# A change to a kernel

A Trainium2 kernel in raw Bass. Each change is traced through the code before it is run; then its result is given, and at the end why.

## The inputs

From the reference program:

~~~python
kernel_name = 'mk_adaln_attn_ffn_d1_seqx_r8_0d0b8c'
~~~

The reference program's inputs, by name, type and shape:

~~~text
x: float32 [64, 32, 512]
itok_B_0_15: int32 [64]
condB_codebook: float32 [64]
L0_cond_weights: float32 [16, 32, 32]
L0_attn_Wq: float32 [512, 4096]
L0_attn_bq: float32 [4096]
L0_attn_Wk: float32 [512, 4096]
L0_attn_bk: float32 [4096]
L0_attn_Wv: float32 [512, 4096]
L0_attn_bv: float32 [4096]
L0_attn_Wo: float32 [4096, 512]
L0_attn_bo: float32 [512]
L0_attn_gq: float32 [4096]
L0_attn_gk: float32 [4096]
L0_cond2_weight: float32 [512, 512]
L0_cond2_scale_log: float32 [512, 4, 1]
L0_cond2_lora_A: float32 [64, 512]
L0_cond2_lora_B: float32 [512, 64]
L0_ffn_A: float32 [8, 16, 512]
L0_ffn_B: float32 [8, 512, 16]
L0_ffn_Wr: float32 [8, 512]
L0_ffn_br: float32 [8]
~~~

## The kernel

This version passes the check below. Parts that the changes do not touch are left out, as marked.

~~~python
from contextlib import ExitStack
import concourse.bass as bass
from concourse import mybir
F32 = mybir.dt.float32
F32R = mybir.dt.float32r
I32 = mybir.dt.int32
ALU = mybir.AluOpType
ACT = mybir.ActivationFunctionType
AX = mybir.AxisListType.X
P = 128
B, C, D = 64, 32, 512
KI = D // P
# ... lines 13 to 18 left out
CH = TC * P
H = 32
DH = 128
INNER = H * DH
S16 = 16
NP = H // 2
# ... lines 25 to 27 left out
RANK = 64
# ... lines 29 to 34 left out
BIG = 3.0e38
MAGIC = 12582912.0
LOG2E = 1.4426950408889634
LN2_HI, LN2_LO = 0.693359375, -2.12194440e-4
TAYLOR = [1 / 5040, 1 / 720, 1 / 120, 1 / 24, 1 / 6, 1 / 2, 1.0]
N_QK = 2 * H
N_V = 32
N_ST = N_QK + N_V
QUADS = 8
STEPS = NCH * NP
# ... lines 45 to 63 stand in the diff
    v_spill = nc.dram_tensor("v_spill", (NP, NT, P, 2 * DH), F32, kind="Internal").ap()
    with ExitStack() as ctx:
        def sb(name, shape, dt=F32):
            return ctx.enter_context(nc.sbuf_tensor(name, shape, dt))
        def sem(name):
            return ctx.enter_context(nc.semaphore(name))
        vec = sb("vec", [P, H, 5])
        ident = sb("ident", [P, P])
        ones = sb("ones", [P, C])
        rqk = sb("rqk", [P, NT * C])
# ... lines 74 to 97 left out
        qreg = sb("qreg", [P, 4096])
# ... lines 99 to 109 left out
        with ExitStack() as mem_b:
            wo_main = mem_b.enter_context(nc.sbuf_tensor("wo_main", [P, 14, 2, 1024], F32R))
            ot = mem_b.enter_context(nc.sbuf_tensor("ot", [P, 2, 2, 2, CH], F32R))
            wo_tail = mem_b.enter_context(nc.sbuf_tensor("wo_tail", [P, 2, 2, 1024], F32R))
        mixw = qreg[:, 0:2048].rearrange("p (t n) -> p t n", t=NT)
        cw = qreg[0:S16, 2048:3072]
        idx_f = qreg[0:S16, 3072:3136]
        onehot = qreg[0:S16, 3136:3200]
        row_f = qreg[0:S16, 3200:3201]
# ... lines 119 to 121 left out
        tt = ({j: sqst[:, j, :] for j in (1, 2, 3, 4)},
              {j: qreg[:, 1536 + j * 512:2048 + j * 512] for j in (1, 2, 3, 4)})
# ... lines 124 to 129 left out
        qv = (qreg[:, 0:1024], accr[:, 0:1024])
        update = (qreg[:, 1024:2048], accr[:, 2048:3072])
        qf = (qreg[:, 2048:3072], accr[:, 1024:2048])
        qm = qreg[:, 3072:4096]
        la = (qreg[0:RANK, 3072:3584], accr[0:RANK, 3072:3584])
        lbt = (qreg[0:RANK, 3584:4096], accr[0:RANK, 3584:4096])
        s_v = qreg[:, 0:2048]
# ... lines 137 to 141 left out
        pt = qreg[:, 0:2048].rearrange("p (a h t n) -> p a h t n", a=2, h=2, t=TC)
        vb_first = qreg[:, 3072:4096].rearrange("p (t n) -> p t n", t=TC)
# ... lines 144 to 154 left out
        rl = qreg[:, 2048:2048 + TC * LR].rearrange("p (t n) -> p t n", t=TC)
        low_s = qreg[:, 2624:3136].rearrange("p (t n) -> p t n", t=TC)
        low_t = qreg[:, 3136:3648]
        def wo_slot(p):
            return wo_main[:, p] if p < 14 else wo_tail[:, p - 14]
        bank = [ctx.enter_context(nc.psum_tensor(f"bank{i}", [P, 512], F32)) for i in range(8)]
        def bank_a(s):
            return bank[4 - 4 * (s % 2)]
        def bank_b(s):
            return bank[5 - 4 * (s % 2)]
        def bank_c(s):
            return bank[6 - 4 * (s % 2)]
        def values(b):
            return vb_first if b in (1, 3) else vb[b % 2]
        def pv_bank(b, r):
            return bank[4 + 2 * (b % 2) + r]
# ... lines 171 to 174 left out
        def mix_bank(g, r):
            return bank[4 * (g == 1) + r]
        def mix_block(q, j):
            src = bank[0][q * C:(q + 1) * C, :].rearrange("p (m t j) -> p j t m", m=C // NB, j=NB)[:, j]
# ... lines 179 to 183 left out
        ld_quant = [sem("ld_quant0"), sem("ld_quant1")]
# ... lines 185 to 187 left out
        ld_vraw = [sem("ld_vraw0"), sem("ld_vraw1")]
# ... lines 189 to 218 left out
        scored = sem("scored")
# ... lines 220 to 225 left out
        v_lo = {j: sem(f"v{j}_lo") for j in range(1, 8)}
        sv_added = {g: sem(f"sv{g}_added") for g in (1, 2, 3, 4)}
# ... lines 228 to 230 left out
        w_eff_done = sem("w_eff_done")
        stat_done = sem("stat_done")
# ... lines 233 to 235 left out
        pt_zero = sem("pt_zero")
# ... lines 237 to 272 left out
        def sq_slot(count):
            return sqst[:, (count - 1 - SQ_DIRECT) % 3, :]
# ... lines 275 to 280 left out
        def _(sp):
# ... lines 282 to 300 left out
            sp.dma_start(qv[0], w2[:, 0:1024]).then_inc(ld_quant[0], 16)
            sp.dma_start(la[0], lora_a).then_inc(ld_quant[0], 16)
            sp.dma_start(lbt[0], lora_bt).then_inc(ld_quant[0], 16)
            def load_v_raw(g, half):
                if g == 0 and half == 0:
                    sp.wait_ge(w_lo[1], H)
                    sp.wait_ge(w_lo[4], H)
                    sp.wait_ge(s_added[3], H)
                    sp.wait_ge(s_added[4], H)
                elif g == 0:
                    for k in (6, 7, 3):
                        sp.wait_ge(w_lo[k], H)
                elif half == 0:
                    sp.wait_ge(v_lo[1], g)
                    sp.wait_ge(v_lo[2], g)
                    sp.wait_ge(sv_added[4], g)
                else:
                    sp.wait_ge(v_lo[4], g)
                    sp.wait_ge(sv_added[4], g)
                sp.dma_start(wraw[:, half * 1024:(half + 1) * 1024], wv_in[g][:, half * 1024:(half + 1) * 1024])\
                  .then_inc(ld_vraw[half], 16)
            for s in range(1, N_QK):
                if s % 2 == 1 and (s + 3) // 2 < H:
# ... lines 324 to 331 left out
            sp.wait_ge(kept, H)
            sp.dma_start(spill[H - 1], stage).then_inc(spilled, 16)
# ... lines 334 to 346 left out
            def load_v(b):
                if b >= 2:
                    sp.wait_ge(pv_done, b - 1)
                c, p = b // NP, b % NP
# ... lines 351 to 356 left out
            for s in range(N_QK, N_ST):
                u = s - N_QK
                if s == N_ST - 5:
                    for j in (1, 2):
                        sp.wait_ge(v_lo[j], QUADS)
                    sp.wait_ge(sv_added[4], QUADS)
                    sp.wait_ge(spilled, 16 * H)
                    load_scores(0)
                if s == N_ST - 4:
                    sp.wait_ge(v_lo[4], QUADS)
                    load_scores(1)
                    sp.wait_ge(rqk_ready, 1)
                    for c in (11, 12, 21, 22):
                        sp.wait_ge(v_stored[c], 16 * 8)
                    load_v(0)
                    load_wo(0)
                if s == N_ST - 2:
                    sp.wait_ge(w_eff_done, 2)
                    load_v(1)
                    load_wo(1)
# ... lines 377 to 382 stand in the diff
                    load_v(2)
                store_v(s, 21, c21_done)
                if s == N_ST - 1:
# ... lines 386 to 396 stand in the diff
            load_scores(2)
            load_wo(3)
            sp.wait_ge(a1_kept, N_ST)
            sp.wait_ge(c11_done, N_ST)
            sp.wait_ge(c22_done, N_ST)
            sp.wait_ge(c12_done, N_ST)
            sp.dma_start(awr_sb, awr).then_inc(ld_awr, 16)
            def load_res(c):
                if c == 0:
                    sp.wait_ge(low_raw, 2)
                elif c == 1:
                    sp.wait_ge(wo_lo, NP)
# ... lines 409 to 414 left out
            for b in range(2, STEPS, 2):
                c, p = b // NP, b % NP
# ... lines 417 to 425 left out
                if b + 2 < NP:
# ... lines 427 to 442 left out
        def _(pe):
            def warm_up(count):
                for _ in range(count):
                    pe.matmul(bank[7][:, 0:P], rqk[:, 0:P], rqk[:, 0:P], start=True, stop=True)
# ... lines 447 to 450 left out
            for m in range(C // NB):
                ins = pe.matmul(bank[0][:, m * B:(m + 1) * B], cw[:, m * P:(m + 1) * P], onehot, start=True, stop=True)
# ... lines 453 to 465 left out
            def lora(ob):
                pe.matmul(bank[7 if ob % 2 else 3][:, :], lbt[ob // 2][:, ob * P:(ob + 1) * P], la[ob // 2],
                          start=True, stop=True).then_inc(lora_done, 1)
            def product(s, j, dst, first):
# ... lines 470 to 478 left out
                else:
                    for tp in range(2):
                        t = 2 * ((s - N_QK) % 4) + tp
                        for kt in range(2):
                            for xpart, lo in ((xs_hi, 0), (xs_hi, 1), (xs_lo, 0)):
                                col = (WV_LO if lo else WV)[j] + kt * 256
# ... lines 485 to 489 left out
            def weights(s, j):
# ... lines 491 to 493 left out
                elif s % 4 == 0:
                    pe.wait_ge(v_lo[j], quad(s) + 1)
            def p1(s):
# ... lines 497 to 500 left out
                elif s <= N_QK + 1:
# ... lines 502 to 543 left out
            def scores(h):
                dst = bank[3 + 4 * (h % 2)]
# ... lines 546 to 562 left out
                ins.then_inc(scored, 1)
            def norm_sums():
                pe.wait_ge(acc_done, N_SQ - SQ_DIRECT)
                pe.wait_ge(kept, H)
                for t in range(NT):
                    for j in range(NB):
                        cols = slice(t * P + j * C, t * P + (j + 1) * C)
                        pe.matmul(bank[3][j * C:(j + 1) * C, t:t + 1], acc[:, 0, cols], ones[:, 0:1], start=True, stop=True)
                for j in range(NB):
                    keys = acc[:, 1, :].rearrange("p (t n) -> p t n", t=NT)[:, :, j * C:(j + 1) * C]
                    ins = pe.matmul(bank[7][j * C:(j + 1) * C, :].rearrange("p (t k) -> p t k", t=NT), ones[:, 0:C], keys,
                                    start=True, stop=True)
                ins.then_inc(stat_done, 1)
# ... lines 576 to 581 left out
            for s in range(N_QK):
# ... lines 583 to 596 left out
                if s in (3, 4):
                    pe.wait_ge(ld_quant[0], 48)
# ... lines 599 to 602 left out
            def pv(b):
                pe.wait_ge(ld_v[b % 2], 16 * (b // 2 + 1))
                pe.wait_ge(pt_ready, b + 1)
                c, p = b // NP, b % NP
                if b >= 2:
                    pe.wait_ge(o_lo, 2 * b - 2)
                elif b == 0:
                    pe.wait_ge(c21_done, N_ST - 1)
                    pe.wait_ge(c12_done, N_ST - 1)
                else:
                    pe.wait_ge(c11_done, N_ST - 1)
# ... lines 614 to 627 left out
                                out = pv_bank(b, r)[d * 64:(d + 1) * 64, (h * TC + t) * 64:(h * TC + t + 1) * 64]
                                ins = pe.matmul(out, values(b)[rows, t, h * DH + d * 64:h * DH + (d + 1) * 64],
                                                pt[rows, b % 2, h, t, r * 64:(r + 1) * 64], start=True, stop=True)
                ins.then_inc(pv_done, 1)
            p5(N_QK)
            p6(N_QK)
            scores(H - 1)
            for s in range(N_QK, N_ST):
                if s > N_QK:
                    p6(s)
# ... lines 638 to 644 stand in the diff
                    pe.wait_ge(var_ready, 2)
                    lora(2)
                    lora(3)
                p7(s)
                if s + 1 < N_ST:
                    p2(s + 1)
                else:
                    pv(0)
                    pv(1)
                p4(s)
                p3(s)
            def project_out(b, outputs=range(KI)):
                c, p = b // NP, b % NP
# ... lines 658 to 660 left out
                for i in outputs:
                    if b == 0:
                        pe.wait_ge((c21_done, c12_done, c11_done, lora_used)[i], 4 if i == 3 else N_ST)
                    elif p == 0:
                        pe.wait_ge(res_done, KI * (c - 1) + i + 1)
                    k = 0
                    for h in range(2):
                        col = h * D + i * P
                        for wpart, opart in ((0, 0), (0, 1), (1, 0)):
                            ins = pe.matmul(bank[i][:, :], wo_slot(p)[:, wpart, col:col + P], ot[:, b % 2, opart, h, :],
                                            start=(p == 0 and k == 0), stop=(p == NP - 1 and k == 5))
                            k += 1
                    if p == NP - 1:
                        ins.then_inc(o_sum, 1)
                    elif i == outputs[-1]:
                        ins.then_inc(o_done, 1)
            def low_product(half):
                pe.wait_ge(w_eff_done, 2)
                pe.wait_ge(ld_awr, 16)
                for i in (2 * half, 2 * half + 1):
                    for ob in range(KI):
                        at = (ob % 2) * D + i * P
                        ins = pe.matmul(bank[4 + half][:, (i % 2) * LR:(i % 2 + 1) * LR], qf[ob // 2][:, at:at + P],
                                        awr_sb[:, ob, :], start=(ob == 0), stop=(ob == KI - 1))
                ins.then_inc(low_raw, 1)
            def job_bank(c, k):
                return bank[(7, 4, 5, 6, 7, 4, 5)[k] if c == NCH - 1 else (4, 5, 4, 4, 5, 4, 5)[k]]
# ... lines 688 to 719 left out
            for b in range(2, STEPS, 2):
                c, p = b // NP, b % NP
# ... lines 722 to 725 left out
                if b == 4:
                    low_product(0)
                    low_product(1)
                if c >= 1:
                    if p == 2:
                        low_rank(c - 1, 0)
                        low_rank(c - 1, 1)
                    if p == 6:
                        transpose_low(c - 1)
                    if p in (8, 10):
# ... lines 736 to 744 stand in the diff
        def _(act):
            act.dma_start(idx_i[:, :], cond_idx).then_inc(ld_cond, 16)
            act.dma_start(cb[:, :], codebook).then_inc(ld_code, 16)
            act.dma_start(sl[:, :], scale_log).then_inc(ld_code, 16)
            act.dma_start(vec[:, :, :], vecs).then_inc(ld_vec, 16)
            act.wait_ge(const_done, 1)
            act.activation(qn[:, 0:1], ones[:, 0:1], ACT.Copy)
            def split_qk(g, h):
                col, n, src = {1: (0, 512, 0), 6: (1024, 512, 1024), 7: (2048, 256, 1536), 3: (2560, 256, 1792),
                               4: (3072 + 512 * (h % 2), 256, 768)}[g]
# ... lines 755 to 761 left out
                elif h >= 1:
                    act.wait_ge(p_done[{1: 2, 6: 5, 7: 7, 3: 3}[g]], 2 * h)
                act.activation(wa[:, col:col + n], wraw[:, src:src + n], ACT.Copy).then_inc(w_hi[g], 1)
            def split_v(j, q):
                if j in (1, 2):
                    act.wait_ge(ld_vraw[0], 16 * (q + 1))
                elif j == 4:
                    act.wait_ge(ld_vraw[1], 16 * (q + 1))
                else:
                    act.wait_ge(sv_added[{6: 2, 5: 1, 7: 3, 3: 4}[j]], q + 1)
                if q >= 1:
                    act.wait_ge(p_done[j], N_QK + 4 * q)
                elif j == 1:
                    act.wait_ge(p_done[2], N_QK)
                elif j == 2:
                    act.wait_ge(p_done[4], N_QK - 2)
# ... lines 778 to 783 stand in the diff
                act.activation(wv[:, WV[j]:WV[j] + 512], v_raw[j], ACT.Copy).then_inc(v_hi[j], 1)
            act.wait_ge(mix_zero, 1)
            act.wait_ge(mix_raw, 1)
            for q in (2, 3):
                for j in range(NB):
                    dst, src = mix_block(q, j)
                    act.activation(dst, src, ACT.Copy).then_inc(mix_done, 1)
            def x_blocks(g):
                n, kt = g // 2, g % 2
                cols = slice(n * CH, (n + 1) * CH)
                act.wait_ge(mixed, 4 * g + 1)
                act.activation(xs_hi[:, 0, kt, cols], mix_bank(g, 0)[:, :], ACT.Copy).then_inc(x_act, 1)
# ... lines 796 to 798 left out
                act.activation(b12[g % 2], mix_bank(g, 1)[:, :], ACT.Copy).then_inc(x_act, 1)
                act.wait_ge(mixed, 4 * g + 3)
                act.activation(xs_hi[:, 2, kt, cols], mix_bank(g, 2)[:, :], ACT.Copy).then_inc(x_act, 1)
                act.wait_ge(mixed, 4 * g + 4)
                act.activation(xs_hi[:, 1, kt, cols], mix_bank(g, 3)[:, :], ACT.Copy).then_inc(x_act, 1)
            def x_differences(g):
                n, kt = g // 2, g % 2
                cols = slice(n * CH, (n + 1) * CH)
                for j, slot, made in ((1, 5, 2), (3, 7, 4), (2, 6, 5), (4, 4, 7)):
                    act.wait_ge(x_dve, 7 * g + made)
                    act.activation(xs_hi[:, slot - 1, kt, cols], tt[g % 2][j], ACT.Copy).then_inc(t_hi, 1)
            def keep_a1(s):
# ... lines 811 to 813 left out
                if s < N_QK:
                    act.activation(a1, bank_a(s)[:, :], ACT.Identity, bias=vec[:, s // 2, 0:1], scale=1.0).then_inc(a1_kept, 1)
                else:
                    act.activation(a1, bank_a(s)[:, :], ACT.Copy).then_inc(a1_kept, 1)
            def keep_a2(s):
# ... lines 819 to 821 left out
                if s < N_QK:
                    act.activation(a2[s % 2], bank_a(s)[:, :], ACT.Identity, bias=vec[:, s // 2, 0:1], scale=1.0).then_inc(a2_kept, 1)
                else:
                    act.activation(a2[s % 2], bank_a(s)[:, :], ACT.Copy).then_inc(a2_kept, 1)
            def keep_a3(s):
# ... lines 827 to 829 left out
                if s < N_QK:
                    act.activation(a3, bank_a(s)[:, :], ACT.Identity, bias=vec[:, s // 2, 1:2], scale=1.0).then_inc(a3_kept, 1)
                else:
                    act.activation(a3, bank_a(s)[:, :], ACT.Copy).then_inc(a3_kept, 1)
            def square(count, kind, n, src, bias):
                if count <= SQ_DIRECT:
                    dst = acc_of(kind, n)
                else:
                    if count > SQ_DIRECT + 3:
                        act.wait_ge(acc_done, count - SQ_DIRECT - 3)
                    dst = sq_slot(count)
                if bias is None:
                    act.activation(dst, src, ACT.Square).then_inc(sq_ready, 1)
                else:
                    act.activation(dst, src, ACT.Square, bias=bias, scale=1.0).then_inc(sq_ready, 1)
            def gain(name, s, ready):
                q = blk[name, s % (3 if name == "q_lo" else 2)]
                act.activation(q, q, ACT.Copy, scale=vec[:, s // 2, 3:4]).then_inc(ready, 1)
# ... lines 848 to 864 left out
            for s in range(N_QK):
# ... lines 866 to 873 left out
                act.wait_ge(c11_done, s + 1)
                square(sq_q_lo(s), 0, s % 2, blk["q_lo", s % 3], None)
                gain("q_lo", s, gq_lo)
                h = s // 2
                if s % 2 == 1 and h + 1 < H:
                    split_qk(6, h + 1)
                elif s % 2 == 0 and s >= 2:
                    split_qk(3, h)
                keep_a3(s)
                if s % 2 == 1 and h + 1 < H:
# ... lines 884 to 889 stand in the diff
                if s % 2 == 0 and s >= 2 and h + 1 < H:
                    split_qk(1, h + 1)
                act.wait_ge(p_done[4], s + 1)
                act.activation(blk["k_lo", s % 2], bank_a(s)[:, :], ACT.Identity, bias=vec[:, h, 1:2], scale=1.0)\
                   .then_inc(c21_done, 1)
                square(sq_k_lo(s), 1, s % 2, bank_a(s)[:, :], vec[:, h, 1:2])
                if s == 0:
                    split_qk(4, 1)
                    split_qk(1, 1)
                elif s % 2 == 1:
                    if h + 2 < H:
                        split_qk(4, h + 2)
                if s == N_QK - 2:
                    split_v(1, 0)
                    split_v(2, 0)
# ... lines 905 to 907 left out
            def split_o(p):
                act.wait_ge(ld_wo[p % 2], 16 * (p // 2 + 1))
                if p == 0:
                    act.wait_ge(p_done[1], N_ST)
                elif p == 1:
                    act.wait_ge(p_done[2], N_ST)
                elif p == 2:
                    act.wait_ge(p_done[3], N_ST)
                elif p == 14:
                    act.wait_ge(v_stored[11], 16 * N_V)
                    act.wait_ge(v_stored[22], 16 * N_V)
                act.activation(wo_slot(p)[:, 0, :], wo_raw[p % 2], ACT.Copy).then_inc(wo_hi, 1)
            def out_hi(b, r):
                act.wait_ge(pv_done, b + 1)
                if r == 0 and b >= 2:
                    if (b - 2) % NP == NP - 1:
                        act.wait_ge(o_sum, KI * ((b - 2) // NP + 1))
                    else:
                        act.wait_ge(o_done, b - 1 - (b - 2) // NP)
                for h in range(2):
# ... lines 928 to 948 stand in the diff
                if s + 1 < N_ST:
                    keep_a1(s + 1)
                if r == 2 and q + 1 < QUADS:
                    split_v(1, q + 1)
                keep_a3(s)
                if r == 3 and q + 1 < QUADS:
                    split_v(7, q + 1)
                if r == 2 and q + 1 < QUADS:
                    split_v(2, q + 1)
                if s == N_ST - 1:
                    for b in range(2):
                        out_hi(b, 0)
                        out_hi(b, 1)
                act.wait_ge(p_done[4], s + 1)
                if s == N_QK:
                    act.wait_ge(acc_done, N_SQ - SQ_DIRECT)
                else:
                    act.wait_ge(v_stored[21], 16 * (s - N_QK))
# ... lines 967 to 972 stand in the diff
                    act.wait_ge(var_ready, 1)
                    act.activation(qn[:, :], qv1n[:, :], ACT.Sqrt).then_inc(std_ready, 1)
                    act.wait_ge(var_ready, 2)
                    act.activation(kn, kv, ACT.Sqrt).then_inc(std_ready, 1)
            def low_keep(half):
                act.wait_ge(low_raw, half + 1)
                act.activation(lowmat[:, 2 * half:2 * half + 2, :], bank[4 + half][:, 0:2 * LR].rearrange("p (i n) -> p i n", i=2),
                               ACT.Copy).then_inc(low_ready, 1)
            def expert_exp(c):
                act.wait_ge(logit_shift, c + 1)
                act.activation(lex, lex, ACT.Exp).then_inc(logit_exp, 1)
            def keep_lowt(c):
# ... lines 985 to 987 left out
                act.activation(low_t, bank[5 if c == NCH - 1 else 4][:, :], ACT.Copy).then_inc(lowt_done, 1)
# ... lines 989 to 991 left out
            for b in range(2, STEPS, 2):
                c, p = b // NP, b % NP
                out_hi(b, 0)
                out_hi(b, 1)
                if b + 1 < NP:
# ... lines 997 to 1002 left out
                if b + 2 < NP:
# ... lines 1004 to 1013 left out
        def _(pool):
            pool.memset(rqk[:, 0:P], 1.0).then_inc(warm_ready, 1)
            pool.iota(row_i[:, :], pattern=[[0, 1]], base=0, channel_multiplier=1).then_inc(iota_done, 1)
            pool.memset(ones[:, :], 1.0).then_inc(const_done, 1)
# ... lines 1018 to 1022 left out
            def add_qk(k, h):
                a11, a12, a21, a22 = (wraw[:, i * 256:(i + 1) * 256] for i in range(4))
                s2, s1, s3, s4 = (wraw[:, 1024 + i * 256:1280 + i * 256] for i in range(4))
                if k == 1:
# ... lines 1027 to 1029 left out
                    pool.tensor_tensor(s1, a21, a22, ALU.add).then_inc(s_added[1], 1)
                if k == 2:
                    pool.wait_ge(s_added[1], h + 1)
                    pool.tensor_tensor(s2, s1, a11, ALU.subtract).then_inc(s_added[2], 1)
                if k == 3:
                    if h >= 1:
                        pool.wait_ge(w_lo[7], h)
                    pool.tensor_tensor(s3, a11, a21, ALU.subtract).then_inc(s_added[3], 1)
                if k == 4:
                    pool.wait_ge(s_added[2], h + 1)
# ... lines 1040 to 1061 stand in the diff
                n, kt = g // 2, g % 2
                cols = slice(n * CH, (n + 1) * CH)
                for i, (j, slot) in enumerate(((1, 5), (3, 7), (2, 6), (4, 4))):
                    pool.wait_ge(t_hi, 4 * g + i + 1)
                    pool.tensor_tensor(xs_lo[:, slot - 1, kt, cols], tt[g % 2][j], xs_hi[:, slot - 1, kt, cols].bitcast(F32),
                                       ALU.subtract).then_inc(t_lo, 1)
            def add_square(count, kind, n):
                if count <= SQ_DIRECT:
                    return
                pool.wait_ge(sq_ready, count)
                if count > SQ_DIRECT + 8:
                    pool.wait_ge(acc_done, count - SQ_DIRECT - 8)
                a = acc_of(kind, n)
                pool.tensor_tensor(a, a, sq_slot(count), ALU.add).then_inc(acc_done, 1)
            for g in range(4):
                t_low(g)
            for s in range(N_QK):
# ... lines 1079 to 1086 stand in the diff
                    add_qk(3, 1)
                if s % 2 == 0 and s // 2 + 1 < H:
                    add_qk(4, s // 2 + 1)
                add_square(sq_k_hi(s), 1, s % 2 + 2)
                add_square(sq_k_lo(s), 1, s % 2)
                if s % 2 == 1 and (s + 3) // 2 < H:
                    for k in (1, 2, 3):
                        add_qk(k, (s + 3) // 2)
            add_square(sq_q_hi(N_QK - 1), 0, (N_QK - 1) % 2 + 2)
            def low_v(j, q):
                pool.wait_ge(v_hi[j], q + 1)
                pool.tensor_tensor(wv[:, WV_LO[j]:WV_LO[j] + 512], v_raw[j], wv[:, WV[j]:WV[j] + 512].bitcast(F32),
                                   ALU.subtract).then_inc(v_lo[j], 1)
            def scale_scores(q):
                pool.wait_ge(ld_sc[q % 2], 16 * (q // 2 + 1))
                c = q // 4
                v = sc[q % 2].rearrange("p (h n) -> p h n", h=8)
                keys = rqk[:, c * TC * C:(c + 1) * TC * C].unsqueeze(1).broadcast_to([P, 8, TC * C])
                pool.tensor_tensor(v, v, keys, ALU.mult).then_inc(sm_scaled, 1)
            def normalise(q):
                pool.wait_ge(sm_rinv, q + 1)
                v = sc[q % 2].rearrange("p (m k) -> p m k", k=C)
                pool.tensor_tensor(v, v, rinv[:, :].unsqueeze(2).broadcast_to([P, C, C]), ALU.mult).then_inc(p_ready, 1)
            for q in range(1, QUADS):
# ... lines 1111 to 1119 stand in the diff
            normalise(0)
            def low_o(p):
                pool.wait_ge(wo_hi, p + 1)
                pool.tensor_tensor(wo_slot(p)[:, 1, :], wo_raw[p % 2], wo_slot(p)[:, 0, :].bitcast(F32), ALU.subtract)\
                    .then_inc(wo_lo, 1)
            low_o(0)
            low_o(1)
            normalise(1)
            low_o(2)
            for b in range(2, STEPS, 2):
                if b % 4 == 2 and b // 4 + 2 < NG:
                    scale_scores(b // 4 + 2)
                if b + 1 < NP:
                    low_o(b + 1)
                if b + 2 < NP:
# ... lines 1135 to 1138 left out
        def _(dve):
# ... lines 1140 to 1146 left out
            link(dve.tensor_copy(idx_f, idx_i[:, :]))
            link(dve.tensor_copy(row_f, row_i[:, :]))
            dve.tensor_scalar(onehot, idx_f, row_f, None, ALU.is_equal).then_inc(onehot_done, 1)
            def low_qk(g, h):
                col, n, src = {1: (0, 512, 0), 6: (1024, 512, 1024), 7: (2048, 256, 1536), 3: (2560, 256, 1792),
                               4: (3072 + 512 * (h % 2), 256, 768)}[g]
                dve.wait_ge(w_hi[g], h + 1)
                dve.tensor_tensor(wa[:, col + n:col + 2 * n], wraw[:, src:src + n], wa[:, col:col + n].bitcast(F32),
                                  ALU.subtract).then_inc(w_lo[g], 1)
            def low_v(j):
# ... lines 1157 to 1162 stand in the diff
                dve.wait_ge(ld_code, 32)
                link(dve.tensor_reduce(cbmax[:, 0:1], cb[:, :], AX, ALU.max, apply_absolute_value=True))
                link(dve.tensor_scalar(cbmax[:, 0:1], cbmax[:, 0:1], 1e-8, None, ALU.max))
                link(dve.reciprocal(cbmax[:, 1:2], cbmax[:, 0:1]))
                link(dve.tensor_scalar(cb[:, :], cb[:, :], cbmax[:, 1:2], None, ALU.mult))
                link(dve.tensor_tensor(step[:, 0:NCODE - 1], cb[:, 1:NCODE], cb[:, 0:NCODE - 1], ALU.subtract))
                link(dve.tensor_tensor(thr_t[:, 0:NCODE - 1], cb[:, 1:NCODE], cb[:, 0:NCODE - 1], ALU.add))
                link(dve.memset(thr[:, 0:1], -BIG))
                link(dve.memset(thr[:, NCODE:NCODE + 1], BIG))
                link(dve.tensor_scalar(thr[:, 1:NCODE], thr_t[:, 0:NCODE - 1], 0.5, None, ALU.mult))
# ... lines 1173 to 1178 left out
            def code_scales():
                link(dve.tensor_scalar(sl[:, :], sl[:, :], 88.0, -87.0, ALU.min, ALU.max))
                link(dve.tensor_scalar(ek[:, :], sl[:, :], LOG2E, MAGIC, ALU.mult, ALU.add))
                link(dve.tensor_scalar(ek[:, :], ek[:, :], MAGIC, None, ALU.subtract))
                link(dve.scalar_tensor_tensor(out=er[:, :], in0=ek[:, :], scalar=-LN2_HI, in1=sl[:, :], op0=ALU.mult, op1=ALU.add))
                link(dve.scalar_tensor_tensor(out=er[:, :], in0=ek[:, :], scalar=-LN2_LO, in1=er[:, :], op0=ALU.mult, op1=ALU.add))
                link(dve.tensor_scalar(ep[:, :], er[:, :], TAYLOR[0], None, ALU.mult))
                for coef in TAYLOR[1:]:
                    link(dve.scalar_tensor_tensor(out=ep[:, :], in0=ep[:, :], scalar=coef, in1=er[:, :], op0=ALU.add, op1=ALU.mult))
                link(dve.tensor_scalar(ep[:, :], ep[:, :], 1.0, None, ALU.add))
                link(dve.tensor_scalar(ek[:, :], ek[:, :], 127.0, 8388608.0, ALU.add, ALU.mult))
# ... lines 1190 to 1201 left out
            def x_blocks(g):
# ... lines 1203 to 1205 left out
                def low(slot, src):
                    dve.tensor_tensor(xs_lo[:, slot - 1, kt, cols], src, xs_hi[:, slot - 1, kt, cols].bitcast(F32),
                                      ALU.subtract).then_inc(x_dve, 1)
# ... lines 1209 to 1214 left out
                dve.tensor_tensor(diff[1], b12[g % 2], m11, ALU.subtract).then_inc(x_dve, 1)
                dve.wait_ge(x_act, 4 * g + 3)
                low(3, m22)
                dve.tensor_tensor(diff[3], m22, b12[g % 2], ALU.subtract).then_inc(x_dve, 1)
                dve.wait_ge(x_dve, 7 * g + 2)
                dve.tensor_tensor(diff[2], m22, diff[1], ALU.subtract).then_inc(x_dve, 1)
# ... lines 1221 to 1223 left out
                dve.tensor_tensor(diff[4], m21, diff[2], ALU.subtract).then_inc(x_dve, 1)
            def normalised(ob):
                half, at = ob // 2, slice((ob % 2) * D, (ob % 2 + 1) * D)
                rows, kept = qv[half][:, at], update[half][:, at]
                dve.wait_ge(lora_done, ob + 1)
                dve.tensor_scalar(kept, bank[7 if ob % 2 else 3][:, :], LORA_SCALE, None, ALU.mult).then_inc(lora_used, 1)
                dve.wait_ge(lora_used, ob + 1)
                link(dve.tensor_tensor(rows, rows, kept, ALU.add))
                v = rows.rearrange("p (g n) -> p g n", g=G)
                link(dve.tensor_tensor(v, v, grec[:, ob * G:(ob + 1) * G].unsqueeze(2).broadcast_to([P, G, P]), ALU.mult))
            def first_level(half):
                link(dve.tensor_scalar(qf[half], qv[half], 0.0, cb[:, 0:1], ALU.mult, ALU.add))
            def level(half, t):
                link(dve.tensor_scalar(qm, qv[half], thr[:, t + 1:t + 2], step[:, t:t + 1], ALU.is_gt, ALU.mult))
                link(dve.tensor_tensor(qf[half], qf[half], qm, ALU.add))
            def straight_through(half):
                link(dve.tensor_tensor(qf[half], qf[half], qv[half], ALU.subtract))
                link(dve.tensor_tensor(qf[half], qf[half], qv[half], ALU.add))
            def effective(half):
                v = qf[half].rearrange("p (m n) -> p m n", n=P)
                scales = gscale[:, 8 * half:8 * half + 8].unsqueeze(2).broadcast_to([P, 8, P])
                link(dve.tensor_tensor(v, v, scales, ALU.mult))
                dve.tensor_tensor(qf[half], qf[half], update[half], ALU.add).then_inc(w_eff_done, 1)
            def keep_scores(h):
                dve.wait_ge(scored, h + 1)
# ... lines 1249 to 1252 left out
                dve.tensor_copy(stage, bank[3 + 4 * (h % 2)][:, :]).then_inc(kept, 1)
            def block_11(s):
# ... lines 1255 to 1260 left out
                else:
                    dst = v_out[11]
                    if s == N_QK:
                        dve.wait_ge(scored, H)
                    else:
                        dve.wait_ge(v_stored[11], 16 * (s - N_QK))
                dve.tensor_tensor(dst, bank_c(s)[:, :], a1, ALU.add).then_inc(c11_done, 1)
            def block_22(s):
                dve.wait_ge(p_done[5], s + 1)
                dve.wait_ge(a3_kept, s + 1)
                if s < N_QK:
                    dst = blk["k_hi", s % 2]
                    if s % 2 == 0:
                        dve.wait_ge(scored, s // 2)
# ... lines 1275 to 1278 left out
                dve.tensor_tensor(dst, bank_b(s)[:, :], a3, ALU.add).then_inc(c22_done, 1)
            def block_12(s):
# ... lines 1281 to 1290 left out
                dve.tensor_tensor(dst, bank_b(s)[:, :], a2[s % 2], ALU.add).then_inc(c12_done, 1)
# ... lines 1292 to 1302 left out
            for s in range(N_QK):
# ... lines 1304 to 1315 left out
                if s % 2 == 1 and h + 1 < H:
                    low_qk(6, h + 1)
                elif s % 2 == 0 and s >= 2:
                    low_qk(3, h)
                if s == N_QK - 1:
                    low_v(1)
                    low_v(2)
# ... lines 1323 to 1325 left out
                if s % 2 == 1 and h + 1 < H:
# ... lines 1327 to 1335 left out
                if levels_qk(s) == 2:
                    level(0, taken)
                    taken += 1
                if s == N_QK - 1:
                    low_v(5)
                if s == 0:
                    low_qk(4, 1)
                    low_qk(1, 1)
                elif s % 2 == 1:
                    if h + 2 < H:
# ... lines 1346 to 1358 stand in the diff
            def root_step(a, y, z):
                link(dve.tensor_tensor(z, y, y, ALU.mult))
                link(dve.scalar_tensor_tensor(out=z, in0=z, scalar=-0.5, in1=a, op0=ALU.mult, op1=ALU.mult))
                link(dve.scalar_tensor_tensor(out=y, in0=z, scalar=1.5, in1=y, op0=ALU.add, op1=ALU.mult))
            def variances():
                dve.wait_ge(stat_done, 1)
                dve.wait_ge(spilled, 16 * H)
                dve.tensor_scalar(qv1n[:, :], bank[3][:, 0:NT], 1.0 / INNER, EPS, ALU.mult, ALU.add).then_inc(var_ready, 1)
                dve.tensor_scalar(kv, bank[7][:, :], 1.0 / INNER, EPS, ALU.mult, ALU.add).then_inc(var_ready, 1)
            def norms():
# ... lines 1369 to 1373 left out
            def key_norms():
                root_step(kv, kn, kn2)
                dve.tensor_tensor(rqk[:, :].rearrange("p (t k) -> p t k", k=C), kn.rearrange("p (t k) -> p t k", k=C),
                                  qn[:, :].unsqueeze(2).broadcast_to([P, NT, C]), ALU.mult).then_inc(rqk_ready, 1)
            def shift(q):
# ... lines 1379 to 1381 left out
                dve.tensor_tensor(v, v, mx[:, :].unsqueeze(2).broadcast_to([P, C, C]), ALU.subtract).then_inc(sm_shift, 1)
            def invert(q):
# ... lines 1384 to 1387 left out
                link(dve.tensor_reduce(rsum[:, :], v, AX, ALU.add))
                dve.reciprocal(rinv[:, :], rsum[:, :]).then_inc(sm_rinv, 1)
            def transpose_p(b):
# ... lines 1391 to 1394 left out
                else:
                    dve.wait_ge(pt_zero, 1)
# ... lines 1397 to 1401 left out
            def out_lo(b, r):
                dve.wait_ge(o_hi, 2 * b + r + 1)
                for h in range(2):
                    ins = dve.scalar_tensor_tensor(out=ot_part(ot[:, b % 2, 1, h, :], r), in0=pv_part(b, r, h),
                                                   scalar=vec[:, 2 * (b % NP) + h, 2:3],
                                                   in1=ot_part(ot[:, b % 2, 0, h, :].bitcast(F32), r),
                                                   op0=ALU.add, op1=ALU.subtract)
                ins.then_inc(o_lo, 1)
            taken = 0
            for s in range(N_QK, N_ST):
                u = s - N_QK
# ... lines 1413 to 1419 stand in the diff
                    normalised(2)
                if u == 29:
                    invert(0)
                if levels_v(s):
                    level(1, taken)
                    taken += 1
                if u == 30:
                    transpose_p(0)
                    transpose_p(1)
# ... lines 1429 to 1441 left out
                for _ in range(levels_v(s) - 1):
# ... lines 1443 to 1455 left out
            def residual(c, outputs=range(KI)):
# ... lines 1457 to 1459 left out
                for i in outputs:
                    dve.wait_ge(o_sum, KI * c + i + 1)
                    a = xr[c % 2][:, i, :]
                    dve.scalar_tensor_tensor(out=a, in0=bank[i][:, :], scalar=bo_sb[:, i:i + 1], in1=a,
                                             op0=ALU.add, op1=ALU.add).then_inc(res_done, 1)
            def keep_low(c, half):
                dve.wait_ge(rl_done, 2 * c + half + 1)
                src = bank[(7, 4)[half] if c == NCH - 1 else 4 + half]
                dve.tensor_copy(rl[:, 2 * half:2 * half + 2, :], src[:, 0:2 * LR].rearrange("p (t n) -> p t n", t=2))\
                   .then_inc(rl_kept, 1)
            def logits(c):
                dve.wait_ge(rl_kept, 2 * c + 2)
                logit = rl[:, :, E_ * R_:LR]
                link(dve.tensor_tensor(lex, logit, br_sb[:, :].unsqueeze(1).broadcast_to([P, TC, E_]), ALU.add))
                link(dve.tensor_reduce(lmx, lex, AX, ALU.max))
                dve.tensor_tensor(lex, lex, lmx.unsqueeze(2).broadcast_to([P, TC, E_]), ALU.subtract).then_inc(logit_shift, 1)
            def expert_scores(c):
                dve.wait_ge(logit_exp, c + 1)
                link(dve.tensor_reduce(lsum, lex, AX, ALU.add))
                link(dve.reciprocal(linv, lsum))
                link(dve.scalar_tensor_tensor(out=lex, in0=lex, scalar=OUT_SCALE,
                                              in1=linv.unsqueeze(2).broadcast_to([P, TC, E_]),
                                              op0=ALU.mult, op1=ALU.mult))
                dve.tensor_tensor(low_s.rearrange("p t (e r) -> p t e r", e=E_),
                                  rl[:, :, 0:E_ * R_].rearrange("p t (e r) -> p t e r", e=E_),
                                  lex.unsqueeze(3).broadcast_to([P, TC, E_, R_]), ALU.mult).then_inc(low_scaled, 1)
            def add_expert(c, i):
                dve.wait_ge(fin_raw, KI * c + i + 1)
                a = xr[c % 2][:, i, :]
                src = bank[(6, 7, 4, 5)[i] if c == NCH - 1 else 4 + i % 2]
                dve.tensor_tensor(a, src[:, :], a, ALU.add).then_inc(fin_done, 1)
            for b in range(2, STEPS, 2):
                c, p = b // NP, b % NP
# ... lines 1493 to 1524 left out
def kernel(**inputs):
# ... lines 1526 to 1532 left out
    wq, wk = (a[f"L0_attn_W{n}"].reshape(KI, P, H, DH).transpose(2, 1, 0, 3) for n in "qk")
    wv = a["L0_attn_Wv"].reshape(KI, P, QUADS, 2, 2 * DH).transpose(2, 1, 3, 0, 4).reshape(QUADS, P, -1)
    wo = a["L0_attn_Wo"].reshape(NP, 2, DH, D).transpose(0, 2, 1, 3).reshape(NP, P, -1)
    laid = {
# ... lines 1537 to 1539 left out
        "cond_idx": np.broadcast_to(a["itok_B_0_15"], (S16, B)),
        "codebook": np.broadcast_to(a["condB_codebook"], (P, NCODE)),
        "wqk": np.concatenate([wq, wk], axis=2).reshape(H, P, -1),
# ... lines 1543 to 1546 left out
        "w2": slices(a["L0_cond2_weight"]).reshape(P, -1),
        "scale_log": slices(a["L0_cond2_scale_log"].reshape(D, G)).reshape(P, -1),
        "lora_a": a["L0_cond2_lora_A"],
        "lora_bt": a["L0_cond2_lora_B"].T,
        "awr": slices(np.concatenate([a["L0_ffn_A"].reshape(E_ * R_, D).T, a["L0_ffn_Wr"].T], axis=1)),
        "bmat": a["L0_ffn_B"].transpose(0, 2, 1).reshape(E_ * R_, D),
        "br": np.broadcast_to(a["L0_ffn_br"], (P, E_)),
# ... lines 1554 to 1565 left out
~~~

## The check

Each version is built for the chip and then run in the instruction-level simulator with its race detector on. The run must end, and the outputs must be finite and agree with the reference within bounds. A version can fail by a data race, a semaphore race, a deadlock, NaN or inf, wrong values, a read of memory that it has not written, or a refusal by the build. The simulator fills memory that was never written with NaN and refuses most reads of bytes that still belong to an earlier tile.

## Change 1, to the kernel above

~~~diff
--- before.py
+++ after.py
@@ -45,19 +45,17 @@
 NG = STEPS // 4
 WA = {1: 0, 2: 256, 6: 1024, 5: 1280, 7: 2048, 3: 2560}
 WA_LO = {1: 512, 2: 512, 6: 512, 5: 512, 7: 256, 3: 256, 4: 256}
-WV = {1: 0, 2: 3072, 5: 1536, 6: 2560, 7: 4096, 4: 5120, 3: 6144}
-WV_LO = {1: 512, 2: 1024, 5: 2048, 6: 3584, 7: 4608, 4: 5632, 3: 6656}
+WV = {1: 0, 2: 3072, 5: 1536, 6: 4608, 7: 2560, 4: 5120, 3: 6144}
+WV_LO = {1: 512, 2: 1024, 5: 2048, 6: 3584, 7: 4096, 4: 5632, 3: 6656}
 def wa_cols(j, h):
     return (3072 + 512 * (h % 2)) if j == 4 else WA[j]
 def levels_qk(s):
-    return 0 if s < 5 or s > 58 else 2 if s % 6 == 2 else 1
+    return 0 if s < 5 or s > 58 else 2 if s > 6 and s % 6 == 1 else 1
 def levels_v(s):
     u = s - N_QK
     if u < 5 or u >= 28:
         return {3: 1, 4: 2, 28: 1}.get(u, 0)
-    if u >= 23:
-        return 2 if u == 27 else 3
-    return (3, 2, 3, 2)[u % 4]
+    return 3 if u in (23, 27) else (3, 2, 3, 2)[u % 4]
 def build(nc, x_nat, x_tr, cond_w, cond_idx, codebook, wqk, wv_in, wo_in, vecs, bo, w2, scale_log,
           lora_a, lora_bt, awr, bmat, br, out_t):
     spill = nc.dram_tensor("score_spill", (H, P, NT * C), F32, kind="Internal").ap()
@@ -377,6 +375,11 @@
                 if s == N_QK:
                     store_v(s, 11, c11_done)
                 store_v(s, 22, c22_done)
+                if u == 1:
+                    sp.wait_ge(stat_done, 1)
+                    sp.dma_start(qv[1], w2[:, 1024:2048]).then_inc(ld_quant[1], 16)
+                    sp.dma_start(la[1], lora_a).then_inc(ld_quant[1], 16)
+                    sp.dma_start(lbt[1], lora_bt).then_inc(ld_quant[1], 16)
                 if s + 1 < N_ST:
                     store_v(s + 1, 11, c11_done)
                 else:
@@ -386,11 +389,6 @@
                     load_v(3)
                     load_wo(2)
                 store_v(s, 12, c12_done)
-                if u == 0:
-                    sp.wait_ge(stat_done, 1)
-                    sp.dma_start(qv[1], w2[:, 1024:2048]).then_inc(ld_quant[1], 16)
-                    sp.dma_start(la[1], lora_a).then_inc(ld_quant[1], 16)
-                    sp.dma_start(lbt[1], lora_bt).then_inc(ld_quant[1], 16)
                 if u % 4 == 0 and u // 4 + 1 < QUADS:
                     load_v_raw(u // 4 + 1, 0)
                     load_v_raw(u // 4 + 1, 1)
@@ -638,7 +636,7 @@
                     p5(s)
                 if s + 1 < N_ST:
                     p1(s + 1)
-                if s == N_QK:
+                if s == N_QK + 1:
                     norm_sums()
                 if s == N_QK + 2:
                     pe.wait_ge(ld_quant[1], 48)
@@ -736,9 +734,14 @@
                         expert(c - 1, p - 8)
                         expert(c - 1, p - 7)
                 project_out(b)
+            def hold(count):
+                for _ in range(count):
+                    pe.matmul(bank[0][:, :], wo_slot(NP - 1)[:, 0, 0:P], ot[:, 1, 0, 0, :], start=True, stop=True)
             project_out(STEPS - 1)
             low_rank_last()
+            hold(12)
             transpose_low(NCH - 1)
+            hold(3)
             for i in range(KI):
                 expert(NCH - 1, i)
         @block.scalar
@@ -778,6 +781,8 @@
                 elif j == 5:
                     act.wait_ge(p_done[5], N_QK)
                 elif j == 6:
+                    act.wait_ge(scored, H - 1)
+                elif j == 7:
                     act.wait_ge(p_done[3], N_QK)
                 else:
                     act.wait_ge(scored, H)
@@ -884,6 +889,7 @@
                     split_qk(7, h + 1)
                 if s == N_QK - 1:
                     split_v(5, 0)
+                    split_v(6, 0)
                 keep_a1(s + 1)
                 act.wait_ge(c22_done, s + 1)
                 square(sq_k_hi(s), 1, s % 2 + 2, blk["k_hi", s % 2], None)
@@ -928,21 +934,19 @@
                     ins = act.activation(ot_part(ot[:, b % 2, 0, h, :], r), pv_part(b, r, h), ACT.Identity,
                                          bias=vec[:, 2 * (b % NP) + h, 2:3], scale=1.0)
                 ins.then_inc(o_hi, 1)
-            split_v(6, 0)
             last_q(N_QK - 1)
             gain("q_hi", N_QK - 1, gq_hi)
+            split_v(7, 0)
             for s in range(N_QK, N_ST):
                 q, r = quad(s), s % 4
-                if s == N_QK:
-                    split_v(7, 0)
-                    split_v(3, 0)
-                elif r == 0:
+                if r == 0 and s > N_QK:
                     split_v(3, q)
                 keep_a2(s)
                 if s == N_ST - 3:
                     exponent(0)
                 if s == N_QK:
                     split_v(4, 0)
+                    split_v(3, 0)
                 if r == 3 and q + 1 < QUADS:
                     split_v(6, q + 1)
                     split_v(5, q + 1)
@@ -967,6 +971,11 @@
                 act.activation(v_out[21], bank_a(s)[:, :], ACT.Copy).then_inc(c21_done, 1)
                 if r == 3 and q + 1 < QUADS:
                     split_v(4, q + 1)
+                if s == N_ST - 5:
+                    for j in (6, 5, 7, 3):
+                        act.wait_ge(v_lo[j], QUADS)
+                    act.activation(qreg[:, 0:2048], ones[:, 0:1].broadcast_to([P, 2048]), ACT.Copy, scale=0.0)\
+                       .then_inc(pt_zero, 1)
                 if s == N_ST - 2:
                     split_o(0)
                 if s == N_QK + 1:
@@ -1040,22 +1049,24 @@
                     if h >= 1:
                         pool.wait_ge(w_lo[3], h)
                     pool.tensor_tensor(s4, a12, s2, ALU.subtract).then_inc(s_added[4], 1)
-            def add_v(q):
+            def add_v(q, parts=(1, 2)):
                 a11, a12, a21, a22 = (wraw[:, i * 512:(i + 1) * 512] for i in range(4))
                 s2, s1, s3, s4 = (s_v[:, i * 512:(i + 1) * 512] for i in range(4))
-                pool.wait_ge(ld_vraw[0], 16 * (q + 1))
-                pool.wait_ge(ld_vraw[1], 16 * (q + 1))
-                if q == 0:
-                    pool.wait_ge(w_eff_done, 1)
-                else:
-                    for j in (6, 5, 7, 3):
-                        pool.wait_ge(v_lo[j], q)
-                pool.tensor_tensor(s1, a21, a22, ALU.add).then_inc(sv_added[1], 1)
-                pool.wait_ge(sv_added[1], q + 1)
-                pool.tensor_tensor(s2, s1, a11, ALU.subtract).then_inc(sv_added[2], 1)
-                pool.tensor_tensor(s3, a11, a21, ALU.subtract).then_inc(sv_added[3], 1)
-                pool.wait_ge(sv_added[2], q + 1)
-                pool.tensor_tensor(s4, a12, s2, ALU.subtract).then_inc(sv_added[4], 1)
+                if 1 in parts:
+                    pool.wait_ge(ld_vraw[0], 16 * (q + 1))
+                    pool.wait_ge(ld_vraw[1], 16 * (q + 1))
+                    if q == 0:
+                        pool.wait_ge(w_eff_done, 1)
+                    else:
+                        for j in (6, 5, 7, 3):
+                            pool.wait_ge(v_lo[j], q)
+                    pool.tensor_tensor(s1, a21, a22, ALU.add).then_inc(sv_added[1], 1)
+                    pool.wait_ge(sv_added[1], q + 1)
+                    pool.tensor_tensor(s2, s1, a11, ALU.subtract).then_inc(sv_added[2], 1)
+                if 2 in parts:
+                    pool.tensor_tensor(s3, a11, a21, ALU.subtract).then_inc(sv_added[3], 1)
+                    pool.wait_ge(sv_added[2], q + 1)
+                    pool.tensor_tensor(s4, a12, s2, ALU.subtract).then_inc(sv_added[4], 1)
             for k in (1, 2, 3, 4):
                 add_qk(k, 0)
             def t_low(g):
@@ -1079,8 +1090,10 @@
                 if s >= 1:
                     add_square(sq_q_hi(s - 1), 0, (s - 1) % 2 + 2)
                 if s == N_QK - 1:
-                    add_v(0)
+                    add_v(0, (1,))
                 add_square(sq_q_lo(s), 0, s % 2)
+                if s == N_QK - 1:
+                    add_v(0, (2,))
                 if s == 0:
                     add_qk(1, 1)
                     add_qk(2, 1)
@@ -1111,9 +1124,6 @@
                 add_v(q)
                 for j in (1, 2, 6, 5, 7, 4, 3):
                     low_v(j, q)
-            for j in (6, 5, 7, 3):
-                pool.wait_ge(v_lo[j], QUADS)
-            pool.memset(qreg[:, 0:2048], 0.0).then_inc(pt_zero, 1)
             pool.wait_ge(rqk_ready, 1)
             scale_scores(0)
             scale_scores(1)
@@ -1157,6 +1167,8 @@
                 dve.wait_ge(v_hi[j], 1)
                 if j in (2, 5, 6):
                     dve.wait_ge(p_done[{2: 5, 5: 7, 6: 4}[j]], N_QK)
+                elif j == 7:
+                    dve.wait_ge(scored, H)
                 dve.tensor_tensor(wv[:, WV_LO[j]:WV_LO[j] + 512], v_raw[j], wv[:, WV[j]:WV[j] + 512].bitcast(F32),
                                   ALU.subtract).then_inc(v_lo[j], 1)
             def code_steps():
@@ -1346,13 +1358,13 @@
                         low_qk(4, h + 2)
                 elif h + 1 < H:
                     low_qk(1, h + 1)
+            low_v(6)
             block_12(N_QK - 1)
-            low_v(6)
+            low_v(7)
             keep_scores(H - 1)
-            low_v(7)
+            low_v(4)
             block_11(N_QK)
             low_v(3)
-            low_v(4)
             def inverse_root(a, y, z):
                 link(dve.reciprocal(y, y))
                 root_step(a, y, z)
@@ -1413,7 +1425,7 @@
                 block_22(s)
                 if s + 1 < N_ST:
                     block_11(s + 1)
-                if u == 0:
+                if u == 1:
                     variances()
                 if u == 2:
                     dve.wait_ge(ld_quant[1], 48)
~~~

### Trace

1. The hunks in order:
- Tables: `WV[6]` becomes 4608, `WV[7]` 2560, `WV_LO[7]` 4096; `levels_qk` and `levels_v` are redistributed.
- Sync: the loads of `qv[1]`, `la[1]`, `lbt[1]` (semaphore `ld_quant[1]`) move from the end of u=0 to the middle of u=1.
- PE: `norm_sums()` (banks 3 and 7) moves from s=64 to s=65; new `hold(12)` and `hold(3)` write bank 0.
- ACT: `split_v` gets new waits for j=6 and j=7; `split_v(6,0)`, `split_v(7,0)`, `split_v(3,0)` move; a zero fill of `qreg[:, 0:2048]` with four waits on `v_lo` is added at `s == N_ST - 5`, incrementing `pt_zero`.
- Pool: `add_v` gets parts, and the first quad is split around an `add_square`; the memset of `qreg[:, 0:2048]` goes away, with its four waits.
- DVE: `low_v(7)` waits for `scored`; `low_v(6)`, `low_v(7)`, `low_v(4)` move; `variances()` moves to u=1.

2. Is the new `wv` map free of overlap? Each part is 512 wide. The hi starts are 0, 1536, 2560, 3072, 4608, 5120, 6144, and the lo starts are 512, 1024, 2048, 3584, 4096, 5632, 6656. These are 14 distinct multiples of 512 from 0 to 6656, so no two parts share a column.

3. Are the level counts kept? `levels_qk`: s=5..58 is 54 trips, plus one extra at s=7,13,...,55 (9), total 63; before it was 54 plus 9 for s=8,...,56, also 63. `levels_v`: the even u from 6 to 26 give 11×3=33, the odd u from 5 to 21 give 9×2=18, u=23 and u=27 give 3 each, u=25 gives 2; that is 59, and u=3, 4, 28 give 1+2+1. Total 63, the same as before. `taken` still ends at 63.

4. Is the `wv` reuse of older bytes ordered? Part 7 hi at 2560:3072 covers old `WA[3]` with its lo; the new `act.wait_ge(p_done[3], N_QK)` covers its readers. Part 7 lo at 4096 waits `scored` H on DVE. Part 6 hi at 4608 waits only `scored` H-1. `q_lo` has three slots by s%3; s=62 uses slot 2, s=63 slot 0, and slot 1 was last used by s=61, which head 30 reads, so H-1 suits that slot. Which tensor occupies column 4608 is in lines left out, so this place stays neither faulted nor proven.

5. Can the moved splits at the seam stall? At s=63 ACT's `split_v(6,0)` waits `sv_added[2]` = 1, which `add_v(0, (1,))` gives after `w_eff_done` 1, the same part that feeds `split_v(5,0)` just before. DVE's `low_v(6)` waits `p_done[4]` 64. The needed `keep_a3(63)` is issued on ACT before `split_v(6,0)`.
Next, `low_v(7)` waits `scored` 32. `scores(H - 1)` follows `p6(N_QK)`, whose `v_lo[6]` is already given, and the `q_hi` gain precedes `split_v(7,0)` on ACT.
`low_v(4)` needs `split_v(4,0)`, after `keep_a2(64)`; its visible consumers lie later on DVE. No cycle shows in the printed lines here.

6. Does moving the statistics close a cycle? Sync at u=1 waits `stat_done` after `store_v(65, 22)`; PE reaches `norm_sums` after `p1(66)`, waiting only `acc_done` and `kept`. DVE runs `variances()` at u=1 after `block_11(66)`, and `store_v(65, 11)` was already issued at Sync u=0. ACT takes `var_ready` at the end of s=65, and PE's `lora(2)` takes it at s=66. The sequence advances.

7. The new zero fill. N_ST = 64+32 = 96, so `s == N_ST - 5` is s=91, u=27, r=3, in the seventh quad (q=6). The code there is `for j in (6, 5, 7, 3): act.wait_ge(v_lo[j], QUADS)`, with QUADS = 8. Who gives `v_lo[3]` its eighth increment? The first comes from DVE's `low_v(3)`. The other seven come from Pool's `low_v(3, q)`, q=1..7, each starting with `pool.wait_ge(v_hi[j], q + 1)`. So value 8 needs `v_hi[3]` at 8.

8. Who gives `v_hi[3]`? Only `split_v(3, q)` on ACT. The new loop issues it as follows:
- First trip, s=64: `split_v(3, 0)` after `split_v(4, 0)`, `v_hi[3]` = 1.
- s=68, r=0: `if r == 0 and s > N_QK: split_v(3, q)` with q=1, `v_hi[3]` = 2.
- A middle trip, s=80, q=4: `v_hi[3]` = 5.
- s=88, q=6: `v_hi[3]` = 7.
- s=92, q=7: `v_hi[3]` = 8.

At s=91 the value is therefore 7. Unlike parts 6, 5, 7, 1, 2 and 4, which are split one quad ahead at r=2 or r=3 (`split_v(6, q + 1)` at s=91 and so on), part 3 is split only in the first step of its own quad.

9. Could a hidden line supply the eighth one? The ACT loop for s=64..95 is printed up to the expressions in `split_v` itself. Furthermore `split_v(3, 7)` waits `p_done[3]` ≥ N_QK+28 = 92, which PE gives only once step 91's `p3` has run; this fits the split being at s=92. ACT issues its instructions in order, and the Trainium skill's PSUM page describes the ScalarE queue as strict FIFO, so the wait at s=91 cannot be passed by the split at s=92.

10. Following the stall: ACT waits `v_lo[3]` ≥ 8; Pool's last `low_v(3, 7)` waits `v_hi[3]` ≥ 8; ACT would produce that one step later. In the old code this wait sat on Pool after its own `low_v(3, 7)`, with ACT free to go on to s=92. Moved to ACT it sits in front of the instruction it depends on. PE then lacks `a2_kept` for s=92, DVE its blocks, and Sync its stores.

11. The remaining places. `ones[:, 0:1].broadcast_to` into SBUF with `scale=0.0` is an ordinary ACT copy of finite ones. `hold` writes bank 0, which DVE's last residual also reads; the waits of `low_rank_last` are left out, and the point comes after s=91 anyway.

12. Forecast: the cycle of steps 7 to 10 is certain on every schedule and comes before the tail of `hold`. The open layout question at column 4608 is only possible and looks deliberately matched to slot 1. The run should stop with ACT waiting at s=91.

Verdict before the run: it deadlocks (chance of passing: 3 in 100).

### Result

The version deadlocked.

~~~text
DeadlockException: Deadlock detected!
simulate(): machine quiescent with 42 timeline(s) still parked — deadlock:
  core 0 I-16215: parked on SemWait { wait: SyncWait { sync_type: semaphore, id: 180, ant_name: Some("v3_lo"), wait_mode: sem_ge_imm, wait_value: Some(8), wait_reg: None }, receive_overhead_ns: 8 }
  core 0 I-18088: parked on SemWait { wait: SyncWait { sync_type: semaphore, id: 173, ant_name: Some("v3_hi"), wait_mode: sem_ge_imm, wait_value: Some(8), wait_reg: None }, receive_overhead_ns: 35 }
  core 0 I-20287: parked on SemWait { wait: SyncWait { sync_type: semaphore, id: 145, ant_name: Some("a3_kept"), wait_mode: sem_ge_imm, wait_value: Some(93), wait_reg: None }, receive_overhead_ns: 11 }
  core 0 I-587: parked on SemWait { wait: SyncWait { sync_type: semaphore, id: 149, ant_name: Some("c22_done"), wait_mode: sem_ge_imm, wait_value: Some(93), wait_reg: None }, receive_overhead_ns: 0 }
  core 0 I-9244: parked on SemWait { wait: SyncWait { sync_type: semaphore, id: 144, ant_name: Some("a2_kept"), wait_mode: sem_ge_imm, wait_value: Some(93), wait_reg: None }, receive_overhead_ns: 29 }
[cut]
~~~

## Trying a fix

Steps 7 to 10 found it: I-16215 is ACT's wait for `v3_lo` 8, and I-18088 is Pool's wait for `v3_hi` 8, which `split_v(3, 7)` gives at s=92. The fill must follow that split yet precede `transpose_p(0)` at u=30; the end of s=92 does both.

~~~diff
--- before.py
+++ after.py
@@ -972,5 +972,5 @@
                 if r == 3 and q + 1 < QUADS:
                     split_v(4, q + 1)
-                if s == N_ST - 5:
+                if s == N_ST - 4:
                     for j in (6, 5, 7, 3):
                         act.wait_ge(v_lo[j], QUADS)
~~~

By the end of s=92 ACT has issued all seven splits of the last quad, so Pool can finish `low_v(3, 7)` without anything ACT issues later. `pt_zero` still arrives before DVE needs it at u=30, and the four waits still guard the old bytes. What remains is hidden behind the first fault: `hold` writes bank 0, and its order after DVE's last residual likely rests on waits in the left-out `low_rank_last`. Chance of passing: 85 in 100.

The patched version passed the check.

The pass confirms that the wait can be met at the end of s=92 and that the fill comes early enough for the check; the patched version was not run on a chip. It cures the fault and gives up only one step of the fill's lead over `transpose_p(0)`. The forecast's remark on `hold` and `low_rank_last` was a guess at left-out lines; the run reported no fault there, but shows none of their waits.

## Why change 1 failed

The rule is that an instruction cannot wait for something that needs a later instruction on its own in-order queue. The Trainium skill's PSUM page gives strict FIFO for ScalarE, and the code gives the order.

Before the change these waits stood on Pool after its own last `low_v(3, q)`, so ACT stayed free to issue the last split.

A chip would hang too (not run), since the wait cannot be met on any schedule.

The trace in hindsight. The forecast was right, by the real cause. Steps 7 to 10 decided it, and recounted they hold. So do the 63 levels in both schedules, the 14 distinct `wv` starts, and `p_done[3]` at 92 after step 91.

Step 4 left column 4608 open and step 11 left `hold` open, both for lines not printed. The patched version keeps both unchanged and passed, so in the simulator neither is a fault; for the chip this settles nothing. Step 6's finding that the moved statistics advance agrees with a stall that begins only at the end of ACT's step 91. One remark in step 5 is wrong: it places the visible consumers of `low_v(4)` on DVE, but the printed waits for `v_lo[4]` are on Sync (`load_v_raw` and the loop that calls `load_scores(1)`) and on PE (`pe.wait_ge(v_lo[j], quad(s) + 1)` in `weights`). The stall does not turn on it.

To carry over. When a wait is added or moved, within a queue or to another engine's, count the semaphore it needs and check that whatever its queue must itself contribute to reach that count, direct or through another engine, is issued before the wait.
